# A change to a kernel

A Trainium2 kernel in raw Bass. Each change is traced through the code before it is run; then its result is given, and at the end why.

## The inputs

From the reference program:

~~~python
kernel_name = 'mk_xattn_seq_d2_seqx_r4_f9a3ee'
~~~

The reference program's inputs, by name, type and shape:

~~~text
x: float32 [128, 128, 256]
ctx_1024: float32 [128, 128, 256]
mask_1x1xSxS2_fk1: float32 [1, 1, 128, 128]
mask_Bx1x1xS2_fk0: float32 [128, 1, 1, 128]
L0_xattn_mask: float32 [256, 256]
L0_xattn_wq: float32 [128, 16, 3]
L0_xattn_wk: float32 [128, 16, 3]
L0_xattn_wv: float32 [128, 16, 3]
L0_xattn_gamma: float32 [128]
L0_xattn_beta: float32 [128]
L1_xattn_mha1_wq: float32 [256, 256]
L1_xattn_mha1_bq: float32 [256]
L1_xattn_mha1_wk: float32 [256, 256]
L1_xattn_mha1_bk: float32 [256]
L1_xattn_mha1_wv: float32 [256, 256]
L1_xattn_mha1_bv: float32 [256]
L1_xattn_mha1_wo: float32 [256, 256]
L1_xattn_mha1_bo: float32 [256]
L1_xattn_mha2_wq: float32 [256, 256]
L1_xattn_mha2_bq: float32 [256]
L1_xattn_mha2_wk: float32 [256, 256]
L1_xattn_mha2_bk: float32 [256]
L1_xattn_mha2_wv: float32 [256, 256]
L1_xattn_mha2_bv: float32 [256]
L1_xattn_mha2_wo: float32 [256, 256]
L1_xattn_mha2_bo: float32 [256]
L1_xattn_ffn_w1: float32 [256, 1024]
L1_xattn_ffn_b1: float32 [1024]
L1_xattn_ffn_w2: float32 [1024, 256]
L1_xattn_ffn_b2: float32 [256]
L1_xattn_ln1_g: float32 [256]
L1_xattn_ln1_b: float32 [256]
L1_xattn_ln2_g: float32 [256]
L1_xattn_ln2_b: float32 [256]
L1_xattn_ln3_g: float32 [256]
L1_xattn_ln3_b: float32 [256]
~~~

## The kernel

This version passes the check below. Parts that the changes do not touch are left out, as marked.

~~~python
from contextlib import ExitStack
import concourse.bass as bass
from concourse import mybir
F32 = mybir.dt.float32
BF16 = mybir.dt.bfloat16
F32R = mybir.dt.float32r
ALU = mybir.AluOpType
ACT = mybir.ActivationFunctionType
P = 128
D = 16
TILES = 4
TOK = TILES * P
# ... lines 13 to 19 left out
PLANS = (
    dict(
# ... lines 22 to 28 left out
        work=[((0,), 'values', 1, 0),
              ((2,), 'values', 1, 1),
              ((4,), 'max', 0, 1),
              ((6, 7), 'project', 2, 0),
              ((8,), 'turn_y', -1, 2),
              ((10,), 'project', 2, 1),
# ... lines 35 to 40 left out
    dict(
# ... lines 42 to 48 left out
        work=[((0,), 'turn_y', -1, 1),
              ((1,), 'values', 1, 0),
              ((3,), 'project', 2, 0),
              ((5,), 'max', 0, 1),
              ((5,), 'values', 1, 1),
              ((7,), 'project', 2, 1),
              ((7,), 'turn_y', -1, 2),
              ((9,), 'project', 2, 2),
              ((11,), 'turn_y', -1, 3),
              ((11, 12), 'project', 2, 3),
# ... lines 59 to 62 left out
    dict(
# ... lines 64 to 70 left out
        work=[((1,), 'values', 1, 0),
              ((3,), 'values', 1, 1),
              ((3,), 'turn_y', -1, 2),
              ((5,), 'max', 0, 1),
              ((5, 6), 'project', 2, 0),
              ((7,), 'project', 2, 1),
              ((9,), 'turn_y', -1, 3),
              ((10,), 'project', 2, 2),
              ((11,), 'project', 2, 3),
# ... lines 80 to 85 left out
class Unit:
    def __init__(self, k, par):
        self.k, self.par = k, par
        self.u = 2 * k + par
    def plus(self, n):
        at = self.par + n
        return Unit(self.k + at // 2, at % 2)
    def number(self):
        return self.u if isinstance(self.u, int) else None
def wait_sp(sp, sem, value, passed):
    if isinstance(value, int):
        wait(sp, sem, value)
    else:
        wait_apart(sp, sem, value, passed)
# ... lines 100 to 103 left out
def wait_apart(eng, sem, value, passed):
    eng.wait_ge(sem, value).then_inc(passed, 1)
# ... lines 106 to 117 left out
class WorkBanks:
    def __init__(self, uses, n):
        self.uses, self.n = uses, n
        self.at = {(what, step): (i, off) for i, (_, what, off, step) in enumerate(uses)}
# ... lines 122 to 125 left out
    def before(self, t, place):
        if t.number() is None:
            return len(self.uses) * t.u + place + self.before(Unit(1, 0), 0) - 2 * len(self.uses)
        return sum(0 <= i + off < self.n for i in range(-3, t.u + 1)
                   for p, (_, _, off, _) in enumerate(self.uses) if i < t.u or p < place)
    def number(self, u, what, step):
        place, off = self.at[what, step]
        return self.before(u.plus(-off), place)
    def free(self, u, what, step):
        place, off = self.at[what, step]
        t, place = u.plus(-off), place - 2
        while t.number() is None or t.number() >= -3:
            if place < 0:
                t, place = t.plus(-1), place + len(self.uses)
            elif exists(t.plus(self.uses[place][2]), self.n):
                return self.before(t, place) + 1
            else:
                place -= 2
        return 0
    def in_slot(self, t, slot):
        return [(t.plus(off), what, step, slots.index(slot), len(slots))
                for slots, what, off, step in self.uses if slot in slots and exists(t.plus(off), self.n)]
# ... lines 148 to 159 stand in the diff
    def sb(name, shape, dt=F32):
        c[name] = top.enter_context(nc.sbuf_tensor(name, shape, dt))
        return c[name]
    def sb_mid(name, shape, dt=F32):
        c[name] = mid.enter_context(nc.sbuf_tensor(name, shape, dt))
        return c[name]
    def sb_l0(name, shape, dt=F32):
        c[name] = l0.enter_context(nc.sbuf_tensor(name, shape, dt))
        return c[name]
# ... lines 169 to 189 left out
    c["weights_in"] = {m: top.enter_context(nc.semaphore(f"{m}_weights_in")) for m in ("mha1", "mha2")}
    c["next_w_hi"] = top.enter_context(nc.semaphore("next_w_hi"))
    c["next_w_lo"] = top.enter_context(nc.semaphore("next_w_lo"))
    c["mask2_stored"] = top.enter_context(nc.semaphore("mask2_stored"))
# ... lines 194 to 201 left out
    with ExitStack() as ctx:
        taps = {n: ctx.enter_context(nc.sbuf_tensor(f"taps_{n}", [P, 3, D], F32)) for n in "qkv"}
        group_of = ctx.enter_context(nc.sbuf_tensor("group_of", [P, P // D], F32))
        pad = ctx.enter_context(nc.sbuf_tensor("pad_rows", [P, P], F32))
        pad_rest = ctx.enter_context(nc.sbuf_tensor("pad_rest", [P, P], F32))
        pad_parts = ctx.enter_context(nc.sbuf_tensor("pad_parts", [P, 3, P], BF16))
        wo = {m: ctx.enter_context(nc.sbuf_tensor(f"setup_wo_{m}", [P, 2, L], F32)) for m in ("mha1", "mha2")}
        bvw = ctx.enter_context(nc.sbuf_tensor("bv_wide", [P, 4, P], F32))
        ps = [ctx.enter_context(nc.psum_tensor(f"setup_ps{i}", [P, 512], F32)) for i in range(8)]
        grouped = top.enter_context(nc.semaphore("grouped"))
        zeroed = top.enter_context(nc.semaphore("zeroed"))
        ident_zero = top.enter_context(nc.semaphore("ident_zero"))
        ident_ready = top.enter_context(nc.semaphore("ident_ready"))
        loaded = top.enter_context(nc.semaphore("consts_loaded"))
        scaled = top.enter_context(nc.semaphore("masks_scaled"))
        turned = top.enter_context(nc.semaphore("masks_turned"))
        widened = top.enter_context(nc.semaphore("bv_widened"))
        bvwo = top.enter_context(nc.semaphore("bv_times_wo"))
        parted = top.enter_context(nc.semaphore("mask_parts"))
        pad_split = top.enter_context(nc.semaphore("pad_split"))
        done = top.enter_context(nc.semaphore("consts_done"))
        block = ctx.enter_context(nc.Block())
# ... lines 224 to 228 left out
        loads += [(t[:, :], io[f"{m}_{n}"]) for n, ts in (("bq", bq), ("bk", bk), ("bv", bv)) for m, t in ts.items()]
        loads += [(b1[:, :], io["ffn_b1"])] + [(t[:, :], io[n]) for n, t in cols.items()]
        loads += [(wo[m][:, :, :], io[f"{m}_wo"].rearrange("(k p) n -> p k n", p=P)) for m in wo]
        @block.gpsimd
        def _(pool):
            nc.gpsimd.memset(pad[:], 0.0).then_inc(zeroed, 1)
            nc.gpsimd.memset(minus_half[:, :], -0.5)
            nc.gpsimd.memset(ident[:, :], 0.0).then_inc(ident_zero, 1)
            nc.gpsimd.memset(identb[:, :], 0.0).then_inc(ident_zero, 1)
            pool.wait_ge(ident_zero, 2)
            for t in (ident, identb):
                nc.gpsimd.affine_select(out=t[:, :], in_=t[:, :], compare_op=ALU.not_equal, fill=1.0, base=0,
                                        pattern=[[-1, P]], channel_multiplier=1).then_inc(ident_ready, 1)
        @block.sync
        def _(sp):
            sp.wait_ge(zeroed, 1)
            for out, in_ in loads:
                sp.dma_start(out, in_).then_inc(loaded, 16)
            sp.wait_ge(pad_split, 4)
            sp.dma_start(io["mask2_parts"].rearrange("t b m -> b t m"), pad_parts[0:NB, :, :]
                         ).then_inc(c["mask2_stored"], 16)
            sp.wait_ge(c["mask2_stored"], 16)
        @block.vector
        def _(dve):
            dve.wait_ge(loaded, 16 * len(loads))
            for t in (mask0, mask1, pad):
                nc.vector.tensor_scalar(t[:], t[:], MASKED, None, ALU.mult).then_inc(scaled, 1)
            dve.wait_ge(scaled, 3)
            nc.vector.tensor_copy(pad_parts[:, 0, :], upper(pad[:, :])).then_inc(pad_split, 1)
            nc.vector.tensor_tensor(pad_rest[:, :], pad[:, :], upper(pad[:, :]), ALU.subtract).then_inc(pad_split, 1)
            dve.wait_ge(pad_split, 2)
            nc.vector.tensor_copy(pad_parts[:, 1, :], upper(pad_rest[:, :])).then_inc(pad_split, 1)
            nc.vector.tensor_tensor(pad_parts[:, 2, :], pad_rest[:, :], upper(pad_rest[:, :]), ALU.subtract
                                    ).then_inc(pad_split, 1)
            dve.wait_ge(ident_ready, 2)
            nc.vector.tensor_reduce(group_of[:, :], ident[:, :].rearrange("p (g o) -> p g o", o=D),
                                    op=ALU.add, axis=mybir.AxisListType.X).then_inc(grouped, 1)
            dve.wait_ge(grouped, 1)
            for n in "qkv":
                for tap in range(3):
                    out = conv[n][:, tap, :].rearrange("p (g o) -> p g o" if n == "v" else "p (o g) -> p g o", o=D)
                    nc.vector.tensor_tensor(out, taps[n][:, tap, :].unsqueeze(1).to_broadcast([P, P // D, D]),
                                            group_of[:, :].unsqueeze(2).to_broadcast([P, P // D, D]), ALU.mult)
            for m in bq:
                nc.vector.tensor_scalar(bq[m][:, :], bq[m][:, :], float(D) ** -0.5, None, ALU.mult)
            nc.vector.memset(bvw[:], 1.0).then_inc(widened, 1)
            dve.wait_ge(widened, 1)
            for i, m in enumerate(("mha1", "mha2")):
                for kt in range(2):
                    nc.vector.tensor_scalar(bvw[:, 2 * i + kt, :], bvw[:, 2 * i + kt, :], bv[m][:, kt:kt + 1],
                                            None, ALU.mult).then_inc(widened, 1)
            dve.wait_ge(bvwo, 2)
            for i, m in enumerate(("mha1", "mha2")):
                nc.vector.tensor_tensor(rows[f"{m}_bo"][:, :], rows[f"{m}_bo"][:, :], ps[i][:, 0:L], ALU.add)
            dve.wait_ge(turned, 2)
            for a in range(LT):
                nc.vector.tensor_copy(mask0t[:, a, :], ps[2 + a][:, 0:L]).then_inc(parted, 1)
            nc.vector.tensor_copy(ident_r[:, :], ident[:, :])
            dve.wait_ge(parted, LT)
            nc.vector.tensor_copy(mask0t_parts[:, 0, :, :], mask0t[:, :, :]).then_inc(parted, 1)
            dve.wait_ge(parted, LT + 1)
            nc.vector.tensor_tensor(mask0t_parts[:, 1, :, :], mask0t[:, :, :], mask0t_parts[:, 0, :, :], ALU.subtract)
            nc.vector.tensor_copy(mask1t[:, :], ps[4][:, 0:P]).then_inc(done, 1)
        @block.tensor
        def _(pe):
            pe.wait_ge(widened, 5)
            for i, m in enumerate(("mha1", "mha2")):
                for kt in range(2):
                    mm = nc.tensor.matmul(ps[i][:, 0:L], bvw[:, 2 * i + kt, :], wo[m][:, kt, :],
                                          start=(kt == 0), stop=(kt == 1))
                mm.then_inc(bvwo, 1)
            pe.wait_ge(ident_ready, 2)
            pe.wait_ge(scaled, 3)
            for a in range(LT):
                for b in range(LT):
                    mm = nc.tensor.transpose(ps[2 + a][:, b * P:(b + 1) * P], mask0[:, b, a * P:(a + 1) * P], ident[:, :])
            mm.then_inc(turned, 1)
            nc.tensor.transpose(ps[4][:, 0:P], mask1[:, :], ident[:, :]).then_inc(turned, 1)
        @block.scalar
        def _(act):
            act.wait_ge(done, 1)
def attention(nc, top, c, io, phase):
    conv = phase == 0
    name = ("l0", "mha1", "mha2")[phase]
    H = 8 if conv else 16
    QUADS = H // 4
    KT = 2 if conv else 1
    BU = TILES // KT
    N = io["x"].shape[0] // BU
    GROUPS = H // 8
    HALVES = 2 * GROUPS
    VSTEPS = 2
    W = P if conv else 2 * P
    SCALE = 8.0 ** -0.5 if conv else float(D) ** -0.5
    EPS = 1e-5 if conv else 1e-6
    L = io["x"].shape[2]
    KEYS = KT * P
    SH = 512 // KEYS
    SCORED = STACK + (3 if phase == 2 else 0)
    STACKED = SCORED + 3
    ONES = (2 if phase == 2 else 1) * 2 * 16
    RING = 8
# ... lines 331 to 340 stand in the diff
            x_parts = [sb(f"{n}_parts", [P, 2, 2, BU, L + 2], F32R) for n in ("x", "c")]
        elif phase == 1:
            xin = sb("xin", [P, 2, 2, TOK])
            x_rounded = sb("x_rounded", [P, 2, 2, TOK], F32R)
        else:
            xin, cin = sb("xin", [P, 2, TOK]), sb("cin", [P, 2, TOK])
            x_pair = sb("x_pair", [P, 2, 2, TOK], F32R)
            c_pair = sb("c_pair", [P, 2, 2, 2, TOK], F32R)
        if phase == 1:
            weights, w_parts = [], c["mha1_parts"]
        else:
            weights = [c["conv"][n][:, :, :] for n in "qk"] if conv else c["weights"]["mha2"]
            w_parts = [sb(f"w{n}_parts", [P, 2, w.shape[1], w.shape[2]], F32R) for n, w in enumerate(weights)]
        INPUTS = 1 if phase == 1 else 2
        KV = INPUTS - 1
        def raw(n, par):
            if conv:
                return (x_pad, c_pad)[n][:, par, :, :]
            return xin[:, par, :, :] if phase == 1 else (xin, cin)[n][:, :, :]
        def x_part(n, par, part):
            if conv:
                return x_parts[n][:, par, part, :, :]
            if phase == 1:
                return xin[:, par, :, :].bitcast(F32R) if part else x_rounded[:, par, :, :]
            return c_pair[:, par, part, :, :] if n else x_pair[:, part, :, :]
        resid = sb("resid", [P, 2, TILES * W])
        yproj = sb("yproj", [P, 2, TOK])
        parts = sb("parts", [P, 2, HALVES, 3, TOK], BF16)
        stack = sb("stack", [P, 2, 2 * H, TOK], BF16)
        vals = sb("vals", [P, 2, TILES, H, D + 1])
        if phase != 2:
            junk = sb("junk", [P, 2, 512], BF16)
        units_row = sb("units_row", [3, 2 if phase == 2 else 1, TOK if conv else P], BF16)
# ... lines 374 to 386 left out
        y = sb("y", [P, 2, TILES, W]) if phase != 2 else c["carried"][:, :, :, :].rearrange("p (a b) k n -> p a (b k) n", a=2)
        y_t = sb("y_t", [P, 2, TILES * W])
        bank = [ctx.enter_context(nc.psum_tensor(f"{name}_bank{i}", [P, 512], F32)) for i in range(8)]
        work, sbank, tbank, pvbank, fbank = bank[0:2], bank[2:4], bank[4:6], bank[6], bank[7]
        const_ready, row_ready, ones_in = sem("const_ready"), sem("row_ready"), sem("ones_in")
        passed = {e: sem(f"passed_{e}") for e in ("pe", "act", "dve", "pool", "sp")}
# ... lines 393 to 398 left out
        work_mm, work_out = sem("work_mm"), sem("work_out")
        mid_done = sem("mid_done")
        rest_step, split_done = sem("rest_step"), sem("split_done")
# ... lines 402 to 414 left out
        if conv:
            x_units = io["x"].rearrange("(u b) c l -> u c b l", b=BU)
            c_units = io["ctx"].rearrange("(u b) c l -> u c b l", b=BU)
# ... lines 418 to 422 left out
        else:
            src_t, src, dst, dst_t = (("x1t", "x1", "o1", "o1t"), ("o1t", "o1", "o2", "o2t"))[phase - 1]
            xt_units = io[src_t].rearrange("(u b) k p s -> u p k b s", b=BU)
            res_units = io[src].rearrange("(u b) s d -> u s b d", b=BU)
            ct_units = io["ctx_t"].rearrange("(u b) (k p) s -> u p k b s", b=BU, p=P)
            out_rows = io[dst].rearrange("(u b) s d -> u s b d", b=BU)
            out_cols = io[dst_t].rearrange("(u b) k p s -> u p k b s", b=BU)
            bo = c[f"{name}_bo"]
            ln_g, ln_b, ln_gc, ln_bc = (c[f"ln{phase}_{n}"] for n in ("g", "b", "gc", "bc"))
        mask2_units = io["mask2_parts"].rearrange("t (u b) m -> u t (b m)", b=TILES) if phase == 2 else None
        XIN_LOADS = INPUTS if conv else 2 * INPUTS
        HALF_SIDE = [(g, side) for side in range(2) for g in range(GROUPS)]
# ... lines 435 to 440 stand in the diff
        def side_of(sides):
            if len(sides) == 2:
                return slice(0, 2 * H)
            return slice(sides[0], 2 * H, 2) if conv else slice(H * sides[0], H * sides[0] + H)
        def att_chunks():
            return [(j, q, kt) for j in range(TILES) for q in range(QUADS) for kt in range(KT)]
        ATT = att_chunks()
        SCO = [(j, h) for j in range(TILES) for h in range(0, H, SH)]
        assert len(ATT) == len(SCO) == CHUNKS
        plan = PLANS[phase]
        SCORE_SLOT, PV_LAG = plan["score"], plan["pv_lag"]
        SPLIT_SLOT = plan.get("split_slot")
        DVE_MASKS = [i for i in range(CHUNKS) if phase != 2 and i not in plan["pe_masks"]]
        banks = WorkBanks(plan["work"], N)
        P_SLOT = [slots[-1] for slots, what, _, _ in plan["work"] if what == "project"]
# ... lines 456 to 468 left out
        def vector_in(t, slot, pos, steps="dve_steps"):
# ... lines 470 to 472 left out
        def work_count(u, what, step):
            return banks.number(u, what, step) + 1
        def turned(u, j, back=0):
            v, i = u.plus((j - back) // TILES), (j - back) % TILES
            return work_count(v, "turn_y", i) if exists(v, N) else 0
        def projected(u, i):
            return HALVES * u.u + i + 1
        running = ExitStack()
        block = running.enter_context(nc.Block())
        @block.sync
        def _(sp):
            def load(u):
                if phase == 2:
                    wait_sp(sp, x_lo, u.u, passed["sp"])
                    wait_sp(sp, c_lo, u.u, passed["sp"])
                elif exists(u.plus(-2), N):
                    wait_sp(sp, work_mm, work_count(u.plus(-2), "values", VSTEPS - 1), passed["sp"])
# ... lines 490 to 497 left out
            def fill_ones():
                sp.wait_ge(row_ready, 2 if phase == 2 else 1)
                for p in range(2):
                    for n, rows, side in ((0, slice(SCORED, STACKED), 1), (1, slice(STACK, SCORED), 0))[0:2 if phase == 2 else 1]:
# ... lines 502 to 504 left out
                        sp.dma_start(to, units_row[:, n, :].unsqueeze(1).to_broadcast(to.shape)).then_inc(ones_in, 16)
            def load_resid(u):
                wait_sp(sp, z_done, TILES * (u.u - 1), passed["sp"])
                sp.dma_start(resid[:, u.par, :].rearrange("p (b d) -> p b d", b=TILES),
                             res_units[u.u]).then_inc(resid_ld[u.par], 16)
            def fill_stack(u, half):
                wait_sp(sp, att_mm, CHUNKS * (u.u - 2) + 8 * (half + 1) if u.number() not in (0, 1) else 0,
                        passed["sp"])
                tokens = slice(2 * half * P, 2 * (half + 1) * P)
                if phase == 2:
# ... lines 515 to 522 stand in the diff
            def store(u):
                wait_sp(sp, y_done, TILES * (u.u + 1), passed["sp"])
                if conv:
                    sp.dma_start(out_cols[u.u], y[:, u.par, :, :]).then_inc(stored[u.par], 16)
                else:
                    sp.dma_start(out_rows[u.u], y[:, u.par, :, :]).then_inc(stored[u.par], 16)
                wait_sp(sp, work_out, turned(u, TILES - 1), passed["sp"])
                if conv:
                    sp.dma_start(out_rows[u.u], y_t[:, u.par, :].rearrange("p (b d) -> p b d", b=BU)
# ... lines 532 to 537 left out
            def body(t):
                if exists(t.plus(1), N):
                    fill_stack(t.plus(1), 1)
                if t.number() == -2:
# ... lines 542 to 550 left out
                if conv and t.number() in (-2, 0):
                    m = "mha1" if t.number() == -2 else "mha2"
                    for n, w in zip(("wq", "wk", "wv", "wo"), c["weights"][m]):
                        sp.dma_start(w, io[f"{m}_{n}"].rearrange("(k p) n -> p k n", p=P)).then_inc(c["weights_in"][m], 16)
            if phase == 2:
# ... lines 556 to 560 left out
        @block.tensor
        def _(pe):
            if phase == 1:
                pe.wait_ge(c["next_w_lo"], len(w_parts))
            pe.wait_ge(const_ready, 1)
            def project_step(u, i, bank_, piece, pieces):
                g, side = HALF_SIDE[i]
                if piece == 0:
                    if i == 0:
                        pe.wait_ge(x_lo, u.u + 1)
                        if u.number() == 0 and phase != 1:
                            pe.wait_ge(w_lo, len(weights))
                    elif side == 1 and g == 0 and phase == 2:
# ... lines 574 to 604 left out
            def score_step(u, i):
# ... lines 606 to 608 left out
                if i == 0 and phase == 2 and u.number() == 0:
# ... lines 610 to 618 left out
            def max_turn(u, half, bank_):
                wait_apart(pe, max_split, 2 * u.u + half + 1, passed["pe"])
# ... lines 621 to 625 left out
            def attend_step(u, i):
                j, q, kt = ATT[i]
                if i % 8 == 0:
                    pe.wait_ge(max_in[i // 8], 16 * (u.u + 1))
                    if u.number() == 0 and i == 0:
                        pe.wait_ge(ones_in, ONES)
                wait(pe, att_exp, CHUNKS * u.u + i - 1)
                key = ((j // KT) * KT + kt) * P
                masked = i in plan["pe_masks"]
                if masked:
                    for part in range(2):
                        mask = c["mask0t_parts"][:, part, kt, (j % 2) * P:(j % 2 + 1) * P]
                        nc.tensor.matmul(tbank[i % 2][:, :].rearrange("p (s l) -> p s l", s=4), c["ident_r"][:, :],
                                         mask.unsqueeze(1).to_broadcast([P, 4, P]), start=part == 0, stop=False)
                for s in range(4):
                    h = 4 * q + s
                    mm = nc.tensor.matmul(tbank[i % 2][:, s * P:(s + 1) * P],
                                          stack[0:STACKED, u.par, place(1, h), key:key + P],
# ... lines 644 to 646 left out
            def pv_tile(u, j):
                if j == 0:
                    pe.wait_ge(work_out, work_count(u, "values", VSTEPS - 1))
                wait(pe, heads_done, TILES * u.u + j)
                pe.wait_ge(att_exp, CHUNKS * u.u + 4 * j + 4)
                for i in range(4 * j, 4 * j + 4):
                    _, q, kt = ATT[i]
# ... lines 654 to 685 left out
            def body(t):
                for slot in range(16):
# ... lines 688 to 693 left out
                    for u, what, step, piece, pieces in banks.in_slot(t, slot):
                        bank_ = work[banks.bank(what, step)]
                        if piece == 0:
                            wait(pe, work_out, banks.free(u, what, step))
                        if what == "project":
                            project_step(u, step, bank_, piece, pieces)
                        elif what == "values":
# ... lines 701 to 713 left out
        @block.scalar
        def _(act):
            def project_out(u, i, bank_):
                g, side = HALF_SIDE[i]
                wait(act, split_done, projected(u, i) - 2)
# ... lines 719 to 724 left out
                for out in (yproj[:, i % 2, :], parts[:, u.par, i, HI, :]):
                    last = nc.scalar.activation(out, bank_[:, :], ACT.Identity, **args)
                last.then_inc(work_out, 1)
            def value_out(u, i, bank_):
                if i == 0:
                    wait(act, att_pv, TILES * (u.u - 1))
                nc.scalar.activation(vals[:, u.par, 2 * i:2 * i + 2, :, 0:D],
                                     bank_[:, 0:2 * H * D].rearrange("p (j h d) -> p j h d", j=2, d=D), ACT.Copy
                                     ).then_inc(work_out, 1)
            def max_rows_out(u, half, bank_):
# ... lines 735 to 738 left out
                nc.scalar.activation(max_rows[:, :], bank_[0:3 * H, 0:P].bitcast(BF16), ACT.Copy).then_inc(work_out, 1)
                act.wait_ge(work_out, work_count(u, "max", half))
                act.dma_start(stack[SCORED:STACKED, u.par, side_of((0,)), 2 * half * P:2 * (half + 1) * P], max_rows[:, :]
                              ).then_inc(max_in[half], 16)
            def exp_step(u, i):
# ... lines 744 to 747 left out
                else:
                    act.wait_ge(att_masked, len(DVE_MASKS) * u.u + DVE_MASKS.index(i) + 1)
# ... lines 750 to 759 left out
            def y_out(u, j, bank_):
# ... lines 761 to 766 left out
                last.then_inc(work_out, 1)
            def round_x(u):
# ... lines 769 to 772 left out
                readers = [(u.plus(-1), "project", GROUPS - 1)] if phase == 2 and exists(u.plus(-1), N) else []
                readers += [(u.plus(-2), "values", VSTEPS - 1)] if exists(u.plus(-2), N) else []
                if readers:
                    act.wait_ge(work_mm, work_count(*max(readers, key=lambda at: banks.at[at[1:]][0])))
# ... lines 777 to 779 left out
            def mid_part(u, i):
                act.wait_ge(rest_step, HALVES * u.u + i + 1)
                nc.scalar.activation(parts[:, u.par, i, MID, :], yproj[:, i % 2, :], ACT.Copy).then_inc(mid_done, 1)
# ... lines 783 to 787 left out
            def body(t):
                for slot in range(16):
                    if exists(t, N):
                        exp_step(t, slot)
                    for at in products_in(t, slot):
                        heads_copy(*at)
                    if phase != 2:
                        for at in finish_in(t, slot, "normalise"):
                            normalise(*at)
# ... lines 797 to 803 stand in the diff
                            bank_ = work[banks.bank(what, step)]
                            act.wait_ge(work_mm, work_count(u, what, step))
                            {"project": project_out, "values": value_out, "max": max_rows_out, "turn_y": y_out}[what](u, step, bank_)
                    if slot == SPLIT_SLOT and exists(t.plus(3), N):
                        round_x(t.plus(3))
                if conv and t.number() == -1:
                    act.wait_ge(c["weights_in"]["mha1"], 16 * 4)
                    for n, parts_ in enumerate(c["mha1_parts"]):
                        nc.scalar.activation(parts_[:, 0, :, :], c["weights"]["mha1"][n], ACT.Copy
                                             ).then_inc(c["next_w_hi"], 1)
            if phase == 2:
                act.wait_ge(c["weights_in"][name], 16 * 4)
            for n, w in enumerate(weights):
                nc.scalar.activation(w_parts[n][:, 0, :, :], w, ACT.Copy).then_inc(w_hi, 1)
            iterations(nc, act, N, 3, 1, body)
        @block.vector
        def _(dve):
# ... lines 821 to 823 left out
            if phase == 2:
                nc.vector.memset(units_row[:, 1, :], 1.0).then_inc(row_ready, 1)
            for n, w in enumerate(weights):
                dve.wait_ge(w_hi, n + 1)
                nc.vector.tensor_tensor(w_parts[n][:, 1, :, :], w, w_parts[n][:, 0, :, :], ALU.subtract).then_inc(w_lo, 1)
            def rest_of_c(u):
                dve.wait_ge(x_hi, u.u + 1)
                nc.vector.tensor_tensor(x_part(1, u.par, 1), raw(1, u.par), x_part(1, u.par, 0), ALU.subtract
                                        ).then_inc(c_lo, 1)
            def merged_low(u, j):
                dve.wait_ge(mt_out, TILES * u.u + j + 1)
                nc.vector.tensor_tensor(merged_t_parts[:, 1, :, :], fbank[:, 0:2 * P].rearrange("p (a s) -> p a s", a=2),
                                        merged_t_parts[:, 0, :, :], ALU.subtract).then_inc(mt_low, 1)
            def max_of(u, i, piece):
                j, h0 = SCO[i]
                if piece == 0:
                    if i % 8 == 0 and exists(u.plus(-1), N):
                        dve.wait_ge(work_mm, work_count(u.plus(-1), "max", i // 8))
                    wait(dve, score_max, CHUNKS * u.u + i - 1)
                    wait_apart(dve, score_mm, CHUNKS * u.u + i + 1, passed["dve"])
                if phase == 2:
                    if piece == 0:
                        col = (h0 % 8) * GROUPS + h0 // 8
                        nc.vector.tensor_reduce(max_parts[:, j, 0, col:col + SH * GROUPS - 1:GROUPS],
# ... lines 848 to 851 left out
                for s in range(piece * SH // 2, (piece + 1) * SH // 2):
                    cols = slice(s * KEYS, (s + 1) * KEYS)
                    h = h0 + s
                    col = (h % 8) * GROUPS + h // 8
# ... lines 856 to 859 left out
                    ins.then_inc(score_max, 1)
            def mask_scores(u, i):
                j, q, kt = ATT[i]
                dve.wait_ge(att_mm, CHUNKS * u.u + i + 1)
                if conv:
                    l0 = (j % 2) * P
                    mask = c["mask0t"][:, kt, l0:l0 + P]
                else:
                    mask = c["mask1t"][:, :]
# ... lines 869 to 874 stand in the diff
            def normalise(u, j):
                r = j % 2
                dve.wait_ge(rstd_done, TILES * u.u + j + 1)
                nc.vector.tensor_scalar(z[:, r, :], z[:, r, :], moments[:, r, 0:1], rstd[:, r, 0:1],
                                        ALU.subtract, ALU.mult).then_inc(normed, 1)
            def recip(u, j):
                heads = fbank[:, 0:QUADS * P].rearrange("p (h e) -> p h e", e=32)
                dve.wait_ge(turn_mm, TILES * u.u + j + 1)
                nc.vector.reciprocal(recips[:, :].unsqueeze(2), heads[:, :, D:D + 1]).then_inc(recip_done, 1)
# ... lines 884 to 904 left out
            def moments_of(u, j):
                wait_apart(dve, stats_done, TILES * u.u + j + 1, passed["dve"])
# ... lines 907 to 911 left out
            STEP = {"recip": recip, "merge": merge, "add": add, "stats": stats_of, "moments": moments_of,
                    "epsilon": epsilon, "low": merged_low}
            def body(t):
                for slot in range(16):
                    if exists(t, N) and slot in DVE_MASKS:
                        mask_scores(t, slot)
                    for pos in range(3):
                        for u, j, step in vector_in(t, slot, pos):
                            STEP[step](u, j)
# ... lines 921 to 930 stand in the diff
                if conv and t.number() == -1:
                    for n, parts_ in enumerate(c["mha1_parts"]):
                        dve.wait_ge(c["next_w_hi"], n + 1)
                        nc.vector.tensor_tensor(parts_[:, 1, :, :], c["weights"]["mha1"][n], parts_[:, 0, :, :],
                                                ALU.subtract).then_inc(c["next_w_lo"], 1)
            iterations(nc, dve, N, 3 if phase == 2 else 2, 1, body)
        @block.gpsimd
        def _(pool):
            def pad_edges(u):
                wait_apart(pool, xin_ld[u.par], 16 * XIN_LOADS * (u.k + 1), passed["pool"])
                for buf in (x_pad, c_pad):
                    ins = nc.gpsimd.tensor_copy(buf[:, u.par, :, 0:L + 2:L + 1], buf[:, u.par, :, 2:L:L - 3])
                ins.then_inc(padded, 1)
            def rest_of_x(u):
                pool.wait_ge(x_hi, u.u + 1)
                for n in range(2 if conv else 1):
                    ins = nc.gpsimd.tensor_tensor(x_part(n, u.par, 1), raw(n, u.par), x_part(n, u.par, 0), ALU.subtract)
                ins.then_inc(x_lo, 1)
            def add_bias(u):
                pool.wait_ge(resid_ld[u.par], 16 * (u.k + 1))
                r = resid[:, u.par, :].rearrange("p (b d) -> p b d", b=TILES)
# ... lines 952 to 958 stand in the diff
            def low_part(u, i):
                n = HALVES * u.u + i
                rest = yproj[:, i % 2, :]
                pool.wait_ge(mid_done, n + 1)
                nc.gpsimd.tensor_tensor(parts[:, u.par, i, LO, :], rest, parts[:, u.par, i, MID, :], ALU.subtract
                                        ).then_inc(split_done, 1)
            def split_max(u, half):
                m, rest, lo = (max_parts[:, 2 * half:2 * half + 2, part, :] for part in range(3))
                pool.wait_ge(score_max, CHUNKS * u.u + 8 * half + 8)
                nc.gpsimd.tensor_tensor(rest, m, m.bitcast(BF16)[:, :, 1::2], ALU.subtract).then_inc(max_step, 1)
                pool.wait_ge(max_step, 2 * u.u + half + 2)
                nc.gpsimd.tensor_tensor(lo, rest, rest.bitcast(BF16)[:, :, 1::2], ALU.subtract).then_inc(max_split, 1)
# ... lines 971 to 978 left out
            def power(u, j):
# ... lines 980 to 982 left out
                if phase != 2:
                    wait_apart(pool, moments_done, n + 1, passed["pool"])
# ... lines 985 to 987 left out
                if phase != 2:
                    wait_apart(pool, rstd_done, 2 * n + 1, passed["pool"])
                    nc.gpsimd.tensor_scalar(shift[:, j % 2, :], mean, r, -1.0, ALU.mult, ALU.mult).then_inc(rstd_done, 1)
            def affine(u, j):
                n = TILES * u.u + j
                row = y[:, u.par, j, :]
                if j == 0:
                    wait(pool, stored[u.par], 16 * (2 if conv else 3) * u.k)
                pool.wait_ge(normed, n + 1)
                nc.gpsimd.tensor_tensor(row, z[:, j % 2, :], ln_g[:, 0:W], ALU.mult).then_inc(scaled, 1)
# ... lines 998 to 1003 stand in the diff
                    for at in splits_in(t, slot):
                        split_max(*at)
# ... lines 1006 to 1014 stand in the diff
                    if conv and slot == SPLIT_SLOT - 1 and exists(t.plus(3), N):
                        pad_edges(t.plus(3))
                    if slot == SPLIT_SLOT and exists(t.plus(3), N):
# ... lines 1018 to 1024 stand in the diff
    FT = F // P
    N = NB // TILES
    EPS = 1e-6
    with ExitStack() as ctx:
        def sb(n, shape, dt=F32):
            return ctx.enter_context(nc.sbuf_tensor(f"ffn_{n}", shape, dt))
        def sem(n):
            return ctx.enter_context(nc.semaphore(f"ffn_{n}"))
        w1, w2 = sb("w1", [P, 2, F]), sb("w2", [P, FT, L])
# ... lines 1034 to 1042 left out
        hbank = [ctx.enter_context(nc.psum_tensor(f"ffn_h{i}", [P, 512], F32)) for i in range(4)]
        obank = [ctx.enter_context(nc.psum_tensor(f"ffn_o{i}", [P, 512], F32)) for i in range(4)]
# ... lines 1045 to 1055 left out
        passed, passed_sp = sem("passed_dve"), sem("passed_sp")
# ... lines 1057 to 1060 left out
        block = ctx.enter_context(nc.Block())
        @block.sync
        def _(sp):
            sp.dma_start(w1[:, :, :], io["ffn_w1"].rearrange("(k p) n -> p k n", p=P)).then_inc(w_in[0], 16)
            def body(t):
                u = t.plus(2)
                if exists(u, N):
                    wait_sp(sp, x_lo, u.u - 1, passed_sp)
                    for kt in range(2):
                        sp.dma_start(xin[:, u.par, kt, :].rearrange("p (b s) -> p b s", b=TILES),
                                     xt_units[u.u][:, kt]).then_inc(xin_ld[u.par], 16)
                if t.number() == -2:
                    sp.dma_start(w2[:, :, :], io["ffn_w2"].rearrange("(k p) n -> p k n", p=P)).then_inc(w_in[1], 16)
                u = t.plus(-2)
                if exists(u, N):
                    wait_sp(sp, y_done, TILES * (u.u + 1), passed_sp)
                    sp.dma_start(out_units[u.u], y[:, u.par, :, :]).then_inc(stored[u.par], 16)
                if exists(t, N):
                    wait_sp(sp, z_done, TILES * (t.u - 1), passed_sp)
                    sp.dma_start(resid[:, t.par, :, :], res_units[t.u]).then_inc(resid_ld[t.par], 16)
            iterations(nc, sp, N, 2, 2, body)
            for p in range(2):
                sp.wait_ge(stored[p], 16 * (N // 2))
        @block.tensor
        def _(pe):
            pe.wait_ge(weights_lo, 1)
            def hidden_tile(u, f):
                if f == 0:
                    pe.wait_ge(x_lo, u.u + 1)
                wait(pe, h_split, FT * u.u + f - 3)
                for i, (kt, (a, b)) in enumerate((kt, ab) for kt in range(2) for ab in PRODUCTS):
                    mm = nc.tensor.matmul(hbank[f % 4][:, :], w1_parts[:, a, kt, f * P:(f + 1) * P],
                                          x_parts[:, u.par, b, kt, :], start=(i == 0), stop=(i == 5))
                mm.then_inc(h_mm, 1)
            def output_tile(u, j):
                if u.number() != 0:
                    pe.wait_ge(z_done, TILES * (u.u - 1) + j + 1)
                elif j == 0:
                    pe.wait_ge(weights_lo, 2)
                if j == 0:
                    pe.wait_ge(h_split, FT * (u.u + 1))
                for f in range(FT):
                    for i, (a, b) in enumerate(PRODUCTS):
                        mm = nc.tensor.matmul(obank[j][:, 0:L], hidden_parts[:, u.par, b, f, j * P:(j + 1) * P],
                                              w2_parts[:, a, f, :], start=(f == 0 and i == 0),
                                              stop=(f == FT - 1 and i == 2))
                mm.then_inc(o_mm, 1)
            def body(t):
                for f in range(FT):
                    if exists(t, N):
                        hidden_tile(t, f)
                    if f % 2 == 1 and exists(t.plus(-1), N):
                        output_tile(t.plus(-1), f // 2)
            iterations(nc, pe, N, 0, 1, body)
        @block.scalar
        def _(act):
            def split_x(u):
                wait(act, h_mm, FT * (u.u - 1))
                act.wait_ge(xin_ld[u.par], 32 * (u.k + 1))
                nc.scalar.activation(x_parts[:, u.par, 0, :, :], xin[:, u.par, :, :], ACT.Copy).then_inc(x_hi, 1)
            def body(t):
                if exists(t.plus(1), N):
                    split_x(t.plus(1))
                if not exists(t, N):
                    round_weights(1)
                    return
                wait(act, o_mm, TILES * (t.u - 1))
                for f in range(FT):
                    n = FT * t.u + f
                    wait(act, h_split, n - 1)
                    act.wait_ge(h_mm, n + 1)
                    for out in (hidden[:, f % 2, :], hidden_parts[:, t.par, 0, f, :]):
                        last = nc.scalar.activation(out, hbank[f % 4][:, :], ACT.Relu, bias=c["ffn_b1_s"][:, f:f + 1])
                    last.then_inc(h_out, 1)
            def round_weights(i):
                w, w_parts = ((w1, w1_parts), (w2, w2_parts))[i]
                act.wait_ge(w_in[i], 16)
                nc.scalar.activation(w_parts[:, 0, :, :], w[:, :, :], ACT.Copy).then_inc(weights_hi, 1)
            round_weights(0)
            iterations(nc, act, N, 1, 0, body)
        @block.vector
        def _(dve):
            def split_x(u):
                dve.wait_ge(x_hi, u.u + 1)
                nc.vector.tensor_tensor(x_parts[:, u.par, 1, :, :], xin[:, u.par, :, :], x_parts[:, u.par, 0, :, :],
                                        ALU.subtract).then_inc(x_lo, 1)
            def split_hidden(u, f):
                dve.wait_ge(h_out, FT * u.u + f + 1)
                nc.vector.tensor_tensor(hidden_parts[:, u.par, 1, f, :], hidden[:, f % 2, :],
                                        hidden_parts[:, u.par, 0, f, :], ALU.subtract).then_inc(h_split, 1)
# ... lines 1151 to 1158 left out
            def moments_of(u, j):
# ... lines 1160 to 1163 left out
                wait_apart(dve, stats_done, n + 1, passed)
# ... lines 1165 to 1168 left out
            def normalise(u, j):
                r = j % 2
                dve.wait_ge(rstd_done, TILES * u.u + j + 1)
                nc.vector.tensor_scalar(z[:, r, :], z[:, r, :], moments[:, r, 0:1], rstd[:, r, 0:1],
                                        ALU.subtract, ALU.mult).then_inc(normed, 1)
            def body(t):
                if t.number() == 0:
# ... lines 1176 to 1187 left out
            def rest_of_weights(i):
                w, w_parts = ((w1, w1_parts), (w2, w2_parts))[i]
                dve.wait_ge(weights_hi, i + 1)
                nc.vector.tensor_tensor(w_parts[:, 1, :, :], w[:, :, :], w_parts[:, 0, :, :], ALU.subtract
# ... lines 1192 to 1194 left out
        @block.gpsimd
        def _(pool):
            def add_bias(u):
                pool.wait_ge(resid_ld[u.par], 16 * (u.k + 1))
                nc.gpsimd.tensor_tensor(resid[:, u.par, :, :], resid[:, u.par, :, :],
                                        c["ffn_b2"][:, :].unsqueeze(1).to_broadcast([P, TILES, L]), ALU.add
                                        ).then_inc(resid_ready, 1)
            def body(t):
                for j in range(TILES):
                    if j == 2 and exists(t.plus(1), N):
                        add_bias(t.plus(1))
                    n = TILES * t.u + j
                    r = j % 2
                    row = y[:, t.par, j, :]
                    pool.wait_ge(var_done, n + 1)
                    nc.gpsimd.tensor_tensor(rstd[:, r, :], moments[:, r, 1:2], c["minus_half"][:, :], ALU.pow
                                            ).then_inc(rstd_done, 1)
                    if j == 0:
                        wait(pool, stored[t.par], 16 * t.k)
                    pool.wait_ge(normed, n + 1)
                    nc.gpsimd.tensor_tensor(row, z[:, r, :], c["ln3_g"][:, :], ALU.mult).then_inc(scaled, 1)
                    pool.wait_ge(scaled, n + 1)
                    nc.gpsimd.tensor_tensor(row, row, c["ln3_b"][:, :], ALU.add).then_inc(y_done, 1)
            add_bias(Unit(0, 0))
# ... lines 1219 to 1225 stand in the diff
                attention(nc, top, c, io, 0)
            attention(nc, top, c, io, 1)
        attention(nc, top, c, io, 2)
        feed_forward(nc, top, c, io)
def _laid_out(inputs):
    import numpy as np
    a = {k: np.asarray(v) for k, v in inputs.items()}
    out = {"x": a["x"], "ctx": a["ctx_1024"], "x_t": a["x"].transpose(0, 2, 1), "ctx_t": a["ctx_1024"].transpose(0, 2, 1), "mask0": a["L0_xattn_mask"], "mask1": a["mask_1x1xSxS2_fk1"],
           "mask2": a["mask_Bx1x1xS2_fk0"], "gamma": a["L0_xattn_gamma"], "beta": a["L0_xattn_beta"]}
# ... lines 1235 to 1245 left out
    for i in (1, 2, 3):
        for n in "gb":
            out[f"ln{i}_{n}"] = a[f"L1_xattn_ln{i}_{n}"]
    for i in (1, 2):
        for n in "gb":
            out[f"ln{i}_{n}c"] = out[f"ln{i}_{n}"].reshape(2, 128).T
# ... lines 1252 to 1270 left out
~~~

## The check

Each version is built for the chip and then run in the instruction-level simulator with its race detector on. The run must end, and the outputs must be finite and agree with the reference within bounds. A version can fail by a data race, a semaphore race, a deadlock, NaN or inf, wrong values, a read of memory that it has not written, or a refusal by the build. The simulator fills memory that was never written with NaN and refuses most reads of bytes that still belong to an earlier tile.

## Change 1, to the kernel above

~~~diff
--- before.py
+++ after.py
@@ -148,12 +148,6 @@
 def exists(unit, n):
     at = unit.number()
     return at is None or 0 <= at < n
-def reset(nc, sems):
-    with nc.Block() as block:
-        @block.gpsimd
-        def _(pool):
-            for s in sems:
-                pool.sem_clear(s)
 def upper(values):
     return values.bitcast(BF16)[:, 1::2]
 def constants(nc, top, mid, l0, io, c):
@@ -331,10 +325,11 @@
     with ExitStack() as ctx:
         def sb(n, shape, dt=F32):
             return ctx.enter_context(nc.sbuf_tensor(f"{name}_{n}", shape, dt))
-        sems = []
+        signals = c["signals"][phase % 2]
         def sem(n):
-            sems.append(ctx.enter_context(nc.semaphore(f"{name}_{n}")))
-            return sems[-1]
+            if n not in signals:
+                signals[n] = top.enter_context(nc.semaphore(f"{('even', 'odd')[phase % 2]}_{n}"))
+            return signals[n]
         if conv:
             x_pad = sb("x_pad", [P, 2, BU, L + 2])
             c_pad = sb("c_pad", [P, 2, BU, L + 2])
@@ -435,6 +430,7 @@
         FILLS = [(s, pair[0], (0, 1)) for s, pair in enumerate(SLOTS) if conv and pair[0] == pair[1]]
         FILLS += [(s, pair[side], (side,)) for s, pair in enumerate(SLOTS) for side in range(2)
                   if not (conv and pair[0] == pair[1])]
+        FILLS.sort(key=lambda fill: fill[2][-1])
         FILLED = len(FILLS) + (1 if phase == 2 else 0)
         def place(side, h):
             return 2 * h + side if conv else H * side + 2 * (h % 8) + h // 8
@@ -515,8 +511,9 @@
                     sp.dma_start(stack[STACK:SCORED, u.par, side_of((1,)), tokens],
                                  mask2_units[u.u][:, tokens].unsqueeze(1).to_broadcast([3, H, 2 * P])
                                  ).then_inc(stack_in[u.par][half], 16)
-                wait_sp(sp, split_done, projected(u, HALVES - 1), passed["sp"])
-                for s, part, sides in FILLS:
+                for n, (s, part, sides) in enumerate(FILLS):
+                    if n == 0 or sides[-1] != FILLS[n - 1][2][-1]:
+                        wait_sp(sp, split_done, projected(u, GROUPS * (sides[-1] + 1) - 1), passed["sp"])
                     sp.dma_start(stack[s:STACK:len(SLOTS), u.par, side_of(sides), tokens],
                                  parts[:, u.par, GROUPS * sides[0]:GROUPS * (sides[-1] + 1), part, tokens]
                                  ).then_inc(stack_in[u.par][half], 16)
@@ -797,7 +794,7 @@
                     if not conv:
                         for at in finish_in(t, slot, "turn_merged"):
                             merged_out(*at)
-                    if phase != 2 and slot - 1 in P_SLOT and exists(t.plus(2), N):
+                    if phase != 2 and slot - 1 in P_SLOT and exists(t.plus(2), N) and t.number() != -2:
                         mid_part(t.plus(2), P_SLOT.index(slot - 1))
                     for u, what, step, piece, pieces in banks.in_slot(t, slot):
                         if piece == pieces - 1:
@@ -869,6 +866,15 @@
                 bank_ = tbank[i % 2][:, :].rearrange("p (s l) -> p s l", s=4)
                 nc.vector.tensor_tensor(bank_, bank_, mask.unsqueeze(1).to_broadcast([P, 4, P]), ALU.add
                                         ).then_inc(att_masked, 1)
+            def split_first(u, i):
+                rest = yproj[:, i % 2, :]
+                hi, mid, lo = (parts[:, u.par, i, part, :] for part in range(3))
+                dve.wait_ge(work_out, work_count(u, "project", i))
+                nc.vector.tensor_tensor(rest, rest, hi, ALU.subtract).then_inc(rest_step, 1)
+                dve.wait_ge(rest_step, i + 1)
+                nc.vector.tensor_copy(mid, rest).then_inc(mid_done, 1)
+                dve.wait_ge(mid_done, i + 1)
+                nc.vector.tensor_tensor(lo, rest, mid, ALU.subtract).then_inc(split_done, 1)
             def mid_part(u, i):
                 dve.wait_ge(rest_step, HALVES * u.u + i + 1)
                 nc.vector.tensor_copy(parts[:, u.par, i, MID, :], yproj[:, i % 2, :]).then_inc(mid_done, 1)
@@ -921,10 +927,12 @@
                         if pos < 2:
                             for u, i in scores_in(t, slot):
                                 max_of(u, i, pos)
+                    if t.number() == -2 and slot in P_SLOT:
+                        split_first(t.plus(2), P_SLOT.index(slot))
                     if phase == 2:
                         for at in finish_in(t, slot, "normalise"):
                             normalise(*at)
-                        if slot - 1 in P_SLOT and exists(t.plus(2), N):
+                        if slot - 1 in P_SLOT and exists(t.plus(2), N) and t.number() != -2:
                             mid_part(t.plus(2), P_SLOT.index(slot - 1))
                         if slot == SPLIT_SLOT and exists(t.plus(3), N):
                             rest_of_c(t.plus(3))
@@ -952,7 +960,8 @@
                 nc.gpsimd.tensor_tensor(r, r, bo[:, :].unsqueeze(1).to_broadcast([P, TILES, L]), ALU.add
                                         ).then_inc(resid_ready, 1)
             def first_rest(u, i):
-                n = HALVES * u.u + i
+                if u.number() == 1 and i == 0:
+                    pool.wait_ge(split_done, HALVES)
                 pool.wait_ge(work_out, work_count(u, "project", i))
                 rest = yproj[:, i % 2, :]
                 nc.gpsimd.tensor_tensor(rest, rest, parts[:, u.par, i, HI, :], ALU.subtract).then_inc(rest_step, 1)
@@ -998,6 +1007,9 @@
                 pool.wait_ge(scaled, n + 1)
                 nc.gpsimd.tensor_tensor(row, row, ln_b[:, 0:W], ALU.add).then_inc(y_done, 1)
             def body(t):
+                if phase == 1 and t.number() == -3:
+                    for s in c["signals"][0].values():
+                        pool.sem_clear(s)
                 if not conv and exists(t, N):
                     add_bias(t)
                 for slot in range(16):
@@ -1006,9 +1018,9 @@
                     for pos in range(3):
                         for u, j, step in vector_in(t, slot, pos, "pool_steps"):
                             (add if step == "add" else power)(u, j)
-                    if slot in P_SLOT and exists(t.plus(2), N):
+                    if slot in P_SLOT and exists(t.plus(2), N) and t.number() != -2:
                         first_rest(t.plus(2), P_SLOT.index(slot))
-                    if slot - 1 in P_SLOT and exists(t.plus(2), N):
+                    if slot - 1 in P_SLOT and exists(t.plus(2), N) and t.number() != -2:
                         low_part(t.plus(2), P_SLOT.index(slot - 1))
                     for at in finish_in(t, slot, "normalise"):
                         affine(*at)
@@ -1018,7 +1030,6 @@
                         rest_of_x(t.plus(3))
             iterations(nc, pool, N, 3, 1, body)
         running.close()
-        reset(nc, sems)
 def feed_forward(nc, top, c, io):
     NB, _, L = io["x"].shape
     F = io["ffn_w1"].shape[1]
@@ -1219,7 +1230,7 @@
             iterations(nc, pool, N, 1, 0, lambda t: body(t) if exists(t, N) else None)
 def build(nc, io):
     with ExitStack() as top:
-        c = {}
+        c = {"signals": ({}, {})}
         with ExitStack() as mid:
             with ExitStack() as l0:
                 constants(nc, top, mid, l0, io, c)
~~~

### Trace

1. Hunks in diff order.
 - `reset` is removed.
 - `sem` now stores semaphores in `c["signals"][phase % 2]`, entered on `top`. Phases 0 and 2 share the even set; phase 1 has the odd set.
 - `FILLS` is sorted by last side.
 - `fill_stack` waits on `split_done` per side group instead of once.
 - ACT `mid_part` is skipped at t=-2.
 - DVE gains `split_first`, touching `yproj`, `parts`, `rest_step`, `mid_done` and `split_done`.
 - DVE calls `split_first` at t=-2, and its phase 2 `mid_part` is skipped there.
 - Pool `first_rest` drops `n` and gains a wait on `split_done`.
 - Pool in phase 1 clears the even set at t=-3.
 - Pool `first_rest` and `low_part` are skipped at t=-2.
 - The `reset(nc, sems)` call is removed.
 - `c` starts as `{"signals": ({}, {})}`.

2. Could phase 2 meet phase 0's final values? `attention(nc, top, c, io, 1)` runs between them. Its Pool body has `if phase == 1 and t.number() == -3`, and Pool calls `iterations(nc, pool, N, 3, 1, body)`, three units of lead. `Unit(-2, 1).number()` is -3. The loop covers `c["signals"][0].values()`, filled while phase 0 was traced, so every name phase 0 made is cleared. A name first requested by phase 2 has not been incremented earlier. Phase 2 therefore begins with zeros.

3. Is the clear ordered with phase 0's waits and phase 2's increments? `running.close()` ends phase 0's block before phase 1 opens its own. The removed `reset` also cleared straight after that close, so the old clear rested on the same boundary. Phase 1's engines use only the odd objects. Phase 2's block opens after phase 1's closes. The even semaphores are not touched by any engine but Pool in between. `weights_in` and `next_w_lo`, which do cross phases, and `next_w_hi` are separate objects on `top` and outside the dictionaries. The odd set is not cleared, but phase 1 is its only user, and the FFN makes its own semaphores.

4. Is the semaphore count a danger? The Trainium skill gives 256 per NeuronCore. The printed names suggest roughly 55 per set, two sets, about 20 on `top` and 30 or so for the FFN: near 160. The exact lists are left out, but the margin is wide.

5. `split_first` counts, phases 1 and 2 (H=16, GROUPS=2, HALVES=4). At t=-2, u=0. In phase 1 `P_SLOT` is 3, 7, 9, 12; in phase 2 it is 6, 7, 10, 11. For i=0 DVE waits `work_out` for project 0, whose increment follows ACT's write of `yproj[:, 0]` and `parts[..., HI, :]`. It subtracts in place (`rest_step`=1), waits for 1, copies mid (`mid_done`=1), waits for 1, and subtracts into lo (`split_done`=1). Each read of a DVE result follows a semaphore wait, as the skill's VectorE page demands for same-engine reads after writes. At i=3 all three counters reach 4. Phase 0 (GROUPS=1, HALVES=2, slots 7 and 10) ends at 2. The index order hi, mid, lo as 0, 1, 2 depends on the constants HI, MID, LO, whose definition is left out.

6. Can ACT overwrite `yproj` early? `project_out` waits `projected(u, i) - 2`. For u=0 i=2 that is 1, so `split_first(0, 0)` has finished with slot 0. For i=3 it is 2. For u=1 i=0 it is 5-2=3, so i=2, the last user of slot 0, is done. For u=1 i=1 it is 4, covering i=3 in slot 1. Each overwrite is covered.

7. Do two incrementers of one semaphore overlap? `rest_step` is DVE's for 1 to 4, then Pool's. Pool's first is `first_rest(1, 0)`, guarded by `if u.number() == 1 and i == 0: pool.wait_ge(split_done, HALVES)`. DVE's fourth `split_done` comes after its waits on `rest_step` and `mid_done` at 4. Pool thus starts at 5 after all DVE increments. ACT's `mid_part(1, 0)` waits `rest_step` 5, so ACT's first `mid_done` increment is later still. Pool's `low_part(1, 0)` waits `mid_done` 5 and then makes `split_done` 5. In phase 2 the mid copies stay on DVE. For phase 0 the numbers are 2 and then 3. Is t=-1 static, so that `number()` is 1? Pool's lead of 3 makes -3, -2 and -1 prologue units, and the kernel already tests `t.number() == -1` elsewhere. No wait can be met by a mixture.

8. Are any pieces done twice or not at all? At t=-2 Pool and ACT skip u=0, and DVE's phase 2 `mid_part` skips it; DVE does all three parts. At t=-1 the old helpers serve u=1. At t=-3 `exists(t.plus(2), N)` is false. DVE's lead is 2 in phases 0 and 1 and 3 in phase 2, so t=-2 is visited in each. The highest `P_SLOT` is 12, so `slot - 1` stays within the same body. The dropped `n` in `first_rest` is not used in its remaining lines.

9. Could the new DVE waits close a cycle? In phase 2, DVE at t=-2 also runs `rest_of_c(1)` at `SPLIT_SLOT`, waiting `x_hi` 2 from ACT's `round_x(1)`. ACT runs slot by slot with `project_out` before `round_x`; DVE runs `split_first` before `rest_of_c` in the same slot. ACT's `project_out(0, 2)` at slot 10 waits on `split_first(0, 0)` of slot 6, and `project_out(0, 3)` at 11 on that of slot 7. Every dependency points to an earlier slot, or from ACT to DVE within one. In phase 0 the t=-1 weight split on DVE comes after. Pool's wait at t=-1 needs only DVE's t=-2. No cycle forms.

10. `fill_stack`: `HALF_SIDE` is side-major, so side 0 owns i=0..GROUPS-1. For side 0 the wait is `projected(u, GROUPS - 1)`: 4u+2 for GROUPS=2. It reads `parts[:, u.par, 0:2, ...]`, exactly those. Side 1 waits 4u+4 and reads 2:4. For conv, `(0, 1)` fills have `sides[-1]`=1 and wait 2u+2, while reading both. The sort places side 0 first, so each group waits once, and `n == 0` always waits. Since increments 1 to 4 are DVE's in i order and later ones Pool's in i order, a partial count names the right pieces. `pool.wait_ge(mid_done, n + 1)` precedes each Pool low, and mid follows rest, which follows hi, so all three parts are present.

11. Does the earlier fill reach a stack still in use? The `att_mm` wait at the function's head is untouched and guards the overwrite for u-2; the writes still total `FILLED` on `stack_in`. The consumer's wait is left out, but the number of increments is unchanged and each wait on a full count sees the same total. The sort changes only issue order.

12. Operand legality: `split_first` uses SBUF F32 and BF16 operands on DVE, same partitions, no PSUM; the shapes equal those Pool used.

13. No fault was found. The riskiest access is Pool taking over `yproj` and the shared counters at unit 1; `pool.wait_ge(split_done, HALVES)` closes it. The next is the semaphore reuse, closed by the clear in phase 1 between two block boundaries. The forecast is a pass, with remaining doubt on left-out semaphore lists and part constants.

Verdict before the run: it passes the check (chance of passing: 83 in 100).

### Result

The version passed the check.

## Why change 1 passed

A near version failed with a semaphore race:

~~~text
SemaphoreRace: Pool (I-10756) increments semaphore 195:odd_rest_step from 4 to 5 and is not ordered after DVE (I-9387)'s wait for it >= 4, which can be met by DVE (I-9385) (incremented it to 4) and also by this update: on hardware the wait may pass after either.
~~~

From that version to this one:

~~~diff
--- before.py
+++ after.py
@@ -961,5 +961,6 @@
                                         ).then_inc(resid_ready, 1)
             def first_rest(u, i):
-                n = HALVES * u.u + i
+                if u.number() == 1 and i == 0:
+                    pool.wait_ge(split_done, HALVES)
                 pool.wait_ge(work_out, work_count(u, "project", i))
                 rest = yproj[:, i % 2, :]
~~~

The riskiest point is the handover of `rest_step` from DVE to Pool. In phase 1, `HALVES` is 4: `split_first` makes values 1 to 4, and `first_rest(1, 0)` makes 5.

Without the guard, Pool waits only on `work_out` for project 0 of unit 1. ACT's `project_out` before it waits `projected(u, i) - 2`, which is 5 - 2 = 3 on `split_done`. That covers `split_first(0, 2)` but not `split_first(0, 3)`, whose `dve.wait_ge(rest_step, i + 1)` waits for 4. Pool's increment therefore had no order against that wait.

The near version's message names exactly this: Pool takes `odd_rest_step` from 4 to 5, unordered after DVE's wait for >= 4.

The two versions differ in `if u.number() == 1 and i == 0:` with `pool.wait_ge(split_done, HALVES)`. The fourth `split_done` follows DVE's fourth waits on `rest_step` and `mid_done`, so Pool starts after all of them. ACT's `mid_part(1, 0)` waits for `rest_step` 5, so its `mid_done` increment comes later too.

The rule drawn from the message is that an update from a second engine must not be able to stand in for the increment that a wait counts on. Here the guard orders Pool's update after DVE's fourth increment and after DVE's wait for it. The order itself comes from the code. Phase 0, with 2 then 3, follows the same lines. No chip run is shown.

The trace in hindsight. The forecast was right. Step 7 decided it: it named `pool.wait_ge(split_done, HALVES)` and took Pool's first increment to 5 after DVE's waits at 4, which is the pair in the near version's message. Step 6's figure of 3 for unit 1, i=0 shows why ACT's wait alone is too weak.

Recounted: `P_SLOT` 3, 7, 9, 12 and 6, 7, 10, 11; the fill waits 4u+2, 4u+4 and 2u+2; the buffer waits 3 and 4.

Step 4 estimated the semaphore count from left-out lists, and step 5 left the order of HI, MID and LO open; the pass settles both for the simulator. Step 4's "the margin is wide" is not supported: the message numbers `odd_rest_step` 195, and if numbers rise as semaphores are made, the rest of the odd set and the FFN's own have only the 60 numbers from 196 to 255. Steps 2 and 7 also lean on `iterations`, which is not printed.

To carry over. When the first units of a counted semaphore move to another engine, check that the old engine's first increment is ordered after the new engine's last wait on that count, or after the increments which that wait counts; a double-buffer wait that trails by two does not give this.
